# Query/key depthwise convolution accumulated in PSUM banks 5 to 7, with the front stage's PSUM bank and waits rearranged around it

A Trainium2 kernel in raw Bass, reviewed for correctness before it was run.

## The reference

~~~python
import numpy as np
import jax
import jax.numpy as jnp
def _softmax(x, axis=-1):
    return jax.nn.softmax(x, axis=axis)
def _gelu(x):
    return jax.nn.gelu(x, approximate=True)
def _silu(x):
    return jax.nn.silu(x)
def _sigmoid(x):
    return jax.nn.sigmoid(x)
def _layernorm(x, axis=-1, eps=1e-05):
    m = jnp.mean(x, axis=axis, keepdims=True)
    v = jnp.var(x, axis=axis, keepdims=True)
    return (x - m) / jnp.sqrt(v + eps)
def _scatter_add(tgt, idx, src, axis=0):
    return tgt.at[idx].add(src)
def _segment_sum(src, seg, n):
    return jax.ops.segment_sum(src, seg, n)
kernel_name = 'mk_conv_preact_d2_conv_nchw192_r2_d7508c'
def setup_inputs(seed: int=0):
    np.random.seed(seed)
    _w = jnp.asarray
    def _rec_inputs():
        import jax
        import jax.numpy as jnp
        _gk = jax.random.key(seed)
        x = -0.0005058 + 1 * jax.random.normal(jax.random.fold_in(_gk, 1), (8, 96, 48, 48), jnp.float32)
        return x
    x = _rec_inputs()
    def _L0_conv_setup():
        import jax, jax.numpy as jnp
        import numpy as np
        B, C, H, W = (8, 96, 48, 48)
        D_EXP = 192
        D_INNER = 192
        K = 4
        N = 16
        R = 12
        def selective_scan(u, delta, A, Bs, Cs, Dskip):
            uT = u.transpose(3, 0, 1, 2)
            dT = delta.transpose(3, 0, 1, 2)
            BT = Bs.transpose(3, 0, 1, 2)
            CT = Cs.transpose(3, 0, 1, 2)
            h0 = jnp.zeros((u.shape[0], K, u.shape[2], A.shape[-1]), u.dtype)
            def step(h, xs_t):
                d_t, u_t, B_t, C_t = xs_t
                dA = jnp.exp(d_t[..., None] * A)
                h = h * dA + (d_t * u_t)[..., None] * B_t[:, :, None, :]
                y = jnp.einsum('bkdn,bkn->bkd', h, C_t)
                return (h, y)
            _, ys = jax.lax.scan(step, h0, (dT, uT, BT, CT))
            ys = ys.transpose(1, 2, 3, 0)
            return ys + u * Dskip[None, :, :, None]
        key = jax.random.key(seed)
        ks = jax.random.split(key, 9)
        return {'x': jax.random.normal(ks[0], (B, C, H, W), jnp.float32), 'in_proj_w': jax.random.normal(ks[1], (2 * D_EXP, C), jnp.float32) * 0.02, 'conv_w': jax.random.normal(ks[2], (D_EXP, 1, 3, 3), jnp.float32) * 0.1, 'conv_b': jax.random.normal(ks[3], (D_EXP,), jnp.float32) * 0.02, 'x_proj_w': jax.random.normal(ks[4], (K, R + 2 * N, D_INNER), jnp.float32) * 0.05, 'dt_w': jax.random.normal(ks[5], (K, D_INNER, R), jnp.float32) * 0.1, 'dt_b': jax.random.normal(ks[6], (K, D_INNER), jnp.float32) * 0.1, 'A_logs': jax.random.uniform(ks[7], (K * D_INNER, N), jnp.float32, -1.0, 1.0), 'Ds': jnp.ones((K * D_INNER,), jnp.float32), 'ln_w': jnp.ones((D_INNER,), jnp.float32), 'ln_b': jnp.zeros((D_INNER,), jnp.float32), 'out_proj_w': jax.random.normal(ks[8], (C, D_EXP), jnp.float32) * 0.02}
    _L0_conv_all = _L0_conv_setup()
    _L0_conv_in = {k: v for k, v in _L0_conv_all.items() if k in ('in_proj_w', 'conv_w', 'conv_b', 'x_proj_w', 'dt_w', 'dt_b', 'A_logs', 'Ds', 'ln_w', 'ln_b', 'out_proj_w')}
    del _L0_conv_all
    def _L1_conv_setup():
        import jax, jax.numpy as jnp
        import numpy as np
        DIM = 96
        HEADS = 8
        HEAD_DIM = DIM // HEADS
        SCALE = HEAD_DIM ** (-0.5)
        H = W = 32
        EPS = 1e-12
        key = jax.random.key(seed)
        k1, k2, k3, k4 = jax.random.split(key, 4)
        x = jax.random.normal(k1, (1, DIM, H, W), jnp.float32)
        w_qkv = jax.random.normal(k2, (3 * DIM, DIM), jnp.float32) * 0.05
        w_dw = jax.random.normal(k3, (3 * DIM, 1, 3, 3), jnp.float32) * 0.05
        w_proj = jax.random.normal(k4, (DIM, DIM), jnp.float32) * 0.05
        return {'x': x, 'w_qkv': w_qkv, 'w_dw': w_dw, 'w_proj': w_proj}
    _L1_conv_all = _L1_conv_setup()
    _L1_conv_in = {k: v for k, v in _L1_conv_all.items() if k in ('w_qkv', 'w_dw', 'w_proj')}
    del _L1_conv_all
    return {'x': x, 'L0_conv_in_proj_w': _L0_conv_in['in_proj_w'], 'L0_conv_conv_w': _L0_conv_in['conv_w'], 'L0_conv_conv_b': _L0_conv_in['conv_b'], 'L0_conv_x_proj_w': _L0_conv_in['x_proj_w'], 'L0_conv_dt_w': _L0_conv_in['dt_w'], 'L0_conv_dt_b': _L0_conv_in['dt_b'], 'L0_conv_A_logs': _L0_conv_in['A_logs'], 'L0_conv_Ds': _L0_conv_in['Ds'], 'L0_conv_ln_w': _L0_conv_in['ln_w'], 'L0_conv_ln_b': _L0_conv_in['ln_b'], 'L0_conv_out_proj_w': _L0_conv_in['out_proj_w'], 'L1_conv_w_qkv': _L1_conv_in['w_qkv'], 'L1_conv_w_dw': _L1_conv_in['w_dw'], 'L1_conv_w_proj': _L1_conv_in['w_proj']}
def reference(x, L0_conv_in_proj_w, L0_conv_conv_w, L0_conv_conv_b, L0_conv_x_proj_w, L0_conv_dt_w, L0_conv_dt_b, L0_conv_A_logs, L0_conv_Ds, L0_conv_ln_w, L0_conv_ln_b, L0_conv_out_proj_w, L1_conv_w_qkv, L1_conv_w_dw, L1_conv_w_proj):
    import jax
    import jax.numpy as jnp
    def _L0_conv_ref(x, in_proj_w, conv_w, conv_b, x_proj_w, dt_w, dt_b, A_logs, Ds, ln_w, ln_b, out_proj_w):
        import jax, jax.numpy as jnp
        import numpy as np
        B, C, H, W = (8, 96, 48, 48)
        D_EXP = 192
        D_INNER = 192
        K = 4
        N = 16
        R = 12
        def selective_scan(u, delta, A, Bs, Cs, Dskip):
            uT = u.transpose(3, 0, 1, 2)
            dT = delta.transpose(3, 0, 1, 2)
            BT = Bs.transpose(3, 0, 1, 2)
            CT = Cs.transpose(3, 0, 1, 2)
            h0 = jnp.zeros((u.shape[0], K, u.shape[2], A.shape[-1]), u.dtype)
            def step(h, xs_t):
                d_t, u_t, B_t, C_t = xs_t
                dA = jnp.exp(d_t[..., None] * A)
                h = h * dA + (d_t * u_t)[..., None] * B_t[:, :, None, :]
                y = jnp.einsum('bkdn,bkn->bkd', h, C_t)
                return (h, y)
            _, ys = jax.lax.scan(step, h0, (dT, uT, BT, CT))
            ys = ys.transpose(1, 2, 3, 0)
            return ys + u * Dskip[None, :, :, None]
        xz = jnp.einsum('bchw,oc->bohw', x, in_proj_w)
        xx, z = jnp.split(xz, 2, axis=1)
        z1 = jax.nn.gelu(z, approximate=False)
        xx = jax.lax.conv_general_dilated(xx, conv_w, (1, 1), 'SAME', feature_group_count=D_EXP, dimension_numbers=('NCHW', 'OIHW', 'NCHW')) + conv_b[None, :, None, None]
        xx = jax.nn.gelu(xx, approximate=False)
        Bb, Dd, Hh, Ww = xx.shape
        L = Hh * Ww
        x_hw = xx.reshape(Bb, Dd, L)
        x_wh = xx.transpose(0, 1, 3, 2).reshape(Bb, Dd, L)
        xs = jnp.stack([x_hw, x_wh, x_hw[..., ::-1], x_wh[..., ::-1]], axis=1)
        x_dbl = jnp.einsum('bkdl,kcd->bkcl', xs, x_proj_w)
        dts, Bs_, Cs_ = jnp.split(x_dbl, [R, R + N], axis=2)
        dts = jnp.einsum('bkrl,kdr->bkdl', dts, dt_w)
        delta = jax.nn.softplus(dts + dt_b[None, :, :, None])
        A = -jnp.exp(A_logs).reshape(K, D_INNER, N)
        ys = selective_scan(xs, delta, A, Bs_, Cs_, Ds.reshape(K, D_INNER))
        ys = ys[:, 0:2] + ys[:, 2:4, :, ::-1]
        y = ys[:, 0] + ys[:, 1].reshape(Bb, Dd, Ww, Hh).transpose(0, 1, 3, 2).reshape(Bb, Dd, L)
        y = y.transpose(0, 2, 1)
        mu = y.mean(-1, keepdims=True)
        var = ((y - mu) ** 2).mean(-1, keepdims=True)
        y = (y - mu) / jnp.sqrt(var + 1e-05) * ln_w + ln_b
        y = y.reshape(Bb, Hh, Ww, Dd).transpose(0, 3, 1, 2)
        y = y * z1
        out = jnp.einsum('bdhw,cd->bchw', y, out_proj_w)
        return out
    def _L1_conv_ref(x, w_qkv, w_dw, w_proj):
        import jax, jax.numpy as jnp
        import numpy as np
        DIM = 96
        HEADS = 8
        HEAD_DIM = DIM // HEADS
        SCALE = HEAD_DIM ** (-0.5)
        H = W = 32
        EPS = 1e-12
        B, C, h, w = x.shape
        n = h * w
        qkv = jnp.einsum('oc,bchw->bohw', w_qkv, x)
        qkv = jax.lax.conv_general_dilated(qkv, w_dw, window_strides=(1, 1), padding='SAME', dimension_numbers=('NCHW', 'OIHW', 'NCHW'), feature_group_count=3 * C)
        q, k, v = jnp.split(qkv, 3, axis=1)
        def to_heads(t):
            return t.reshape(B, HEADS, HEAD_DIM, n).transpose(0, 1, 3, 2)
        q, k, v = (to_heads(q), to_heads(k), to_heads(v))
        q = q / jnp.maximum(jnp.linalg.norm(q, axis=-1, keepdims=True), EPS)
        k = k / jnp.maximum(jnp.linalg.norm(k, axis=-1, keepdims=True), EPS)
        attn = jax.nn.softmax(jnp.einsum('bhnd,bhmd->bhnm', q, k) * SCALE, axis=-1)
        out = jnp.einsum('bhnm,bhmd->bhnd', attn, v)
        out = out.transpose(0, 1, 3, 2).reshape(B, C, h, w)
        return jnp.einsum('oc,bchw->bohw', w_proj, out)
    def _gn(v, G=32, eps=1e-05):
        B_, C_, H_, W_ = v.shape
        g = v.reshape(B_, G, C_ // G, H_, W_)
        m = jnp.mean(g, axis=(2, 3, 4), keepdims=True)
        s = jnp.var(g, axis=(2, 3, 4), keepdims=True)
        return ((g - m) / jnp.sqrt(s + eps)).reshape(v.shape)
    def _ln_c(v, eps=1e-06):
        m = jnp.mean(v, axis=1, keepdims=True)
        s = jnp.var(v, axis=1, keepdims=True)
        return (v - m) / jnp.sqrt(s + eps)
    def _ln_t(v, eps=1e-05):
        m = jnp.mean(v, axis=-1, keepdims=True)
        s = jnp.var(v, axis=-1, keepdims=True)
        return (v - m) / jnp.sqrt(s + eps)
    def _to_tokens(v):
        B_, C_, H_, W_ = v.shape
        return v.reshape(B_, C_, H_ * W_).transpose(0, 2, 1)
    def _from_tokens(t, like):
        B_, C_, H_, W_ = like.shape
        return t.transpose(0, 2, 1).reshape(B_, C_, H_, W_)
    x = x + _L0_conv_ref(_gn(x), L0_conv_in_proj_w, L0_conv_conv_w, L0_conv_conv_b, L0_conv_x_proj_w, L0_conv_dt_w, L0_conv_dt_b, L0_conv_A_logs, L0_conv_Ds, L0_conv_ln_w, L0_conv_ln_b, L0_conv_out_proj_w)
    x = x + _L1_conv_ref(_gn(x), L1_conv_w_qkv, L1_conv_w_dw, L1_conv_w_proj)
    return x
_drawn_inputs = setup_inputs
def setup_inputs(seed=0):
    import zlib
    import numpy as np
    out = dict(_drawn_inputs(seed))
    spreads = {'L0_conv_Ds': (1.0, 0.6), 'L0_conv_ln_w': (1.0, 0.6), 'L0_conv_ln_b': (0.0, 0.8)}
    factors = {'L0_conv_conv_b': 6.095,
     'L0_conv_x_proj_w': 8.0,
     'L0_conv_dt_w': 28.148,
     'L0_conv_dt_b': 26.367,
     'L0_conv_A_logs': 8.0,
     'L1_conv_w_qkv': 8.0,
     'L1_conv_w_dw': 8.0,
     'L1_conv_w_proj': 8.0}
    for name, (base, spread) in spreads.items():
        noise = np.random.default_rng([zlib.crc32(name.encode()), seed]).standard_normal(out[name].shape)
        drawn = base * np.exp(spread * noise) if base else spread * noise
        out[name] = jnp.asarray(drawn.astype(out[name].dtype))
    for name, factor in factors.items():
        out[name] = (out[name] * factor).astype(out[name].dtype)
    return out
~~~

## The kernel before

This version passed the check below.

Parts that the change does not touch are left out, as marked.

~~~python
from contextlib import ExitStack
import numpy as np
import concourse.bass as bass
from concourse import mybir
F32 = mybir.dt.float32
BF16 = mybir.dt.bfloat16
ALU = mybir.AluOpType
ACT = mybir.ActivationFunctionType
C, H, W = 96, 48, 48
L = H * W
HL = L // 2
DI, DA, DB = 192, 128, 64
K, N, R = 4, 16, 12
PC = 384
NPC = L // PC
SC = 2 * PC
NG = DI // 32
TG = 4
SPT = L // SC
SPG = TG * SPT
DSTEPS = NG * SPG
BODY = 2 * SPG
NS = NG // 2
NT = NG * TG
YP = L // 16
HEADS, HD = 8, 12
HG = 4
MB = L // 128
TERMS = 9
KEY_DMAS = 3
KS_ORDER = (0, 2, 1, 3)
SPLIT = (1, 0)
NORMS = 4
DT_ROWS = {0: 0, 2: 32, 1: 64, 3: 96}
BC_ROWS = {1: 0, 3: 32, 0: 64, 2: 96}
SCALE = float(HD) ** -0.5
NEAR_1 = 2.0 ** -round(np.log2(L))
GN_EPS, LN_EPS, NORM_EPS = 1e-5, 1e-5, 1e-12
PADW = W + 2
PADL = (H + 2) * PADW
PAD2 = (H // 2 + 2) * PADW
RD, LEAD = 6, 5
LN_EXP_TABLES = "natural_log_exp_and_others"
DVE_CHAIN = 35
PIECES = MB * HG
PER_STEP = PIECES // BODY
STRETCHES = K * NS
FRONT = K * NS - NS
CHUNKS = NPC
XC = PC + 2 * W
FRONT_UNITS = tuple((3 + 3 * (c - 2) + i, c, part) for c in range(2, NPC) for i, part in enumerate(("gelu", "out")))
FRONT_SUMS = (4, 7, 10, 13)
PAD10 = 10 * PADW
COPY_O, DEN_MM, DEN_LN, DEN_EXP, DIVIDE, PROJ_MM, PROJ_EV, RESIDUAL = 1, 3, 3, 4, 5, 8, 8, 16
JOBS = 3
LOAD_JOB = (0, 5, 11)
JOB_START = (4, 9, 15)
ACT_STAGES = {"abs": 0, "relu": 0, "exp": 1, "ln": 1}
POOL_STAGES = {"add": 3, "times_u": 4, "u0": 5, "u_rest": 6, "u1": 7, "u2": 8}
ACT_JOBS = sorted((JOB_START[j] + t, j, i, n) for j in range(JOBS) for i, (n, t) in enumerate(ACT_STAGES.items()))
POOL_JOBS = sorted((JOB_START[j] + t, j, i, n) for j in range(JOBS) for i, (n, t) in enumerate(POOL_STAGES.items()))
NA, NP = len(ACT_JOBS), len(POOL_JOBS)
def place(jobs, j, name):
    return 1 + next(i for i, x in enumerate(jobs) if x[1] == j and x[3] == name)
LATE = 6
FIRST_KEYS = (3, 7, 10)
def step_scores(t, late=False):
    if late:
        return range(4 * max(t - LATE, 0), 4 * max(t + 1 - LATE, 0))
    return range(PER_STEP * t, PER_STEP * (t + 1))
def ring_slots(att, prev, prep, scan=True):
# ... lines 72 to 85 left out
RING = 7
SCAN_RING = 2
class Chain:
    def __init__(self, engine, sem, b, count):
        self.engine, self.sem, self.base, self.count, self.n = engine, sem, b * count, count, 0
    def mark(self, ins):
        ins.then_inc(self.sem, 1)
        self.n += 1
        return self.n
    def wait(self, n=None):
        self.engine.wait_ge(self.sem, self.base + (self.n if n is None else n))
    def link(self, ins):
        self.mark(ins)
        self.wait()
    def end(self):
        assert self.n == self.count, (self.n, self.count)
def build(nc, NB, a, out):
    ctx = ExitStack()
    with ctx:
        def sb(name, shape, dt=F32):
            return ctx.enter_context(nc.sbuf_tensor(name, shape, dt))
        def sem(name):
            return ctx.enter_context(nc.semaphore(name))
# ... lines 109 to 184 left out
        ps = ctx.enter_context(nc.psum_tensor("ps", [128, 8, 512], F32))
        BANK_Y, BANK_PV = 6, 7
        flat = ps[:, :, :].rearrange("p b c -> p (b c)")
        U0 = 2 * 512
        xn_dram = nc.dram_tensor("xn_scratch", [NB, C, L], F32).ap()
        u_dram = nc.dram_tensor("u_scratch", [NB, 2, DI, L], F32).ap()
        xd_dram = nc.dram_tensor("xd_scratch", [NB, 2, 128, L], F32).ap()
        part_dram = nc.dram_tensor("part_scratch", [2, NG, 3, 32, L], BF16).ap()
        delta_dram = nc.dram_tensor("delta_scratch", [2, DI, L], F32).ap()
        y_dram = nc.dram_tensor("y_scratch", [2, DI, L], F32).ap()
        qk_dram = nc.dram_tensor("qk_scratch", [2, HEADS, 3, HD, L], BF16).ap()
# ... lines 196 to 219 left out
        def rows(c):
            hf = c // (NPC // 2)
            return slice(64 * hf, 64 * hf + 64), piece(c % (NPC // 2))
        def square(ap):
            return ap.rearrange("p (h w) -> p h w", w=W)
        def swapped(ap):
            return ap.rearrange("p (h w) -> p w h", w=W)
        def window(pad, tap, n=H):
            dy, dx = divmod(tap, 3)
            return pad.rearrange("p (h w) -> p h w", w=PADW)[:, dy:dy + n, dx:dx + W]
        def pad_rows(pad, r, n=PC // W):
            return pad.rearrange("p (h w) -> p h w", w=PADW)[:, r:r + n, 1:1 + W]
        def at_least(engine, name, value):
# ... lines 233 to 244 left out
        def unit_products(act, b, units, fb, front_part):
            work, tmp, direct = units
            for n, (src, w, dst) in enumerate(work):
                i = n - direct
                if i >= 3:
                    act.wait_ge(s["tap_added"], b * 16 + i - 2)
                act.activation(dst if i < 0 else tmp[i % 3], src, ACT.Copy, scale=w).then_inc(s["tap_mult"], 1)
                if fb is not None:
                    for when, c, part in FRONT_UNITS:
                        if when == n:
                            front_part(fb, c, part)
        def unit_sums(pool, b, units, fb, transpose_chunk):
            work, tmp, direct = units
            for n, (_, _, dst) in enumerate(work):
# ... lines 259 to 262 left out
                if i >= direct:
                    pool.wait_ge(s["tap_added"], b * 16 + i - direct + 1)
                pool.tensor_tensor(dst, dst, tmp[i % 3], ALU.add).then_inc(s["tap_added"], 1)
                if fb is not None and n in FRONT_SUMS:
                    transpose_chunk(fb, 2 + FRONT_SUMS.index(n))
        def job_split(engine, kidx, q, j, name, first):
            BI = kidx * NS + q
            d, m = jobs_f[j % 2]
            P = jobs_p[j % 2]
# ... lines 272 to 295 left out
                own("u1")
                ins = engine.tensor_tensor(P[:, 2, :], m, P[:, 1, :], ALU.subtract)
            ins.then_inc(s["job_pool"], 1)
        def rep_third(j, kk, i):
            slot = j * (SPT + 1) + (i - kk) % (SPT + 1)
            return rep[:, slot * SC:(slot + 1) * SC]
        def chunk(kk, i):
            cc = SPT - 1 - i if KS_ORDER[kk] >= 2 else i
            return slice(cc * SC, (cc + 1) * SC)
        def u_slot(t, lo=0, hi=SC):
            return flat[:, U0 + t % 2 * 1024 + lo:U0 + t % 2 * 1024 + hi]
        odd_stage = [y_acc[:, L + i * PC:L + (i + 1) * PC] for i in range(3)]
        def even_count(fb):
            if isinstance(fb, int) and fb < 2:
                return 6 * fb
            return fb * 6 + 6
        def odd_count(fb):
            if isinstance(fb, int) and fb == 0:
                return 0
            return fb * 32 - 32
        def norms_done(fb):
            if isinstance(fb, int) and fb < 2:
                return 3 * fb + 1
            return fb + 3
        def stat_bank(fb):
            return 1 if isinstance(fb, int) and fb == 1 else 2
        def front_bank(fb):
            return 1 if isinstance(fb, int) and fb == 1 else BANK_Y
        loads = [(in_proj, "in_projT"), (conv_w[0], "conv_w_a"), (conv_w[1], "conv_w_b"),
                 (conv_bias[0], "conv_b_a"), (conv_bias[1], "conv_b_b"), (x_proj[0], "x_proj_a"),
                 (x_proj[1], "x_proj_b"), (dt_proj[0], "dt_proj_a"), (dt_proj[1], "dt_proj_b"),
                 (dt_bias[0], "dt_b_a"), (dt_bias[1], "dt_b_b"), (a_cols, "a_logs"), (skip[0], "ds_a"),
                 (skip[1], "ds_b"), (ln_w[0], "ln_w_a"), (ln_w[1], "ln_w_b"), (ln_b[0], "ln_b_a"),
                 (ln_b[1], "ln_b_b"), (out_proj[0], "out_proj_a"), (out_proj[1], "out_proj_b"),
                 (qkv_w, "qkv_wT"), (qkv_taps, "qkv_taps"), (proj_w, "proj_wT"),
                 (pick_channel, "pick_channel"), (sum_states, "sum_states"), (group_mean, "group_mean"),
                 (mean192, "mean192"), (head_ones, "head_ones"), (ident, "ident"), (pick_den, "pick_den")]
        W_LOADED = 16 * len(loads)
        def apart(engine):
            engine.sem_inc(passed[engine.engine], 1)
        def batches(engine, start, enter, directions, back, attention):
            start()
            enter(0)
            directions(0, None, True, 2)
            back(0, 2)
            with engine.Fori(1, NB - 2) as b:
                enter(b)
                directions(b, b - 1, True, b + 2)
                back(b, b + 2)
            enter(NB - 2)
            directions(NB - 2, NB - 3, True, None)
            back(NB - 2, None)
            enter(NB - 1)
            directions(NB - 1, NB - 2, False, None)
            back(NB - 1, None)
# ... lines 351 to 357 left out
        def _(sp):
            for dst, name in loads:
                sp.dma_start(dst[:, :], a[name]).then_inc(s["w_loaded"], 16)
            def load_st(kk, g):
                src = part_dram[kk % 2, g].rearrange("s d l -> (s d) l")
                sp.dma_start(st[g % 2], src).then_inc(st_loaded[g % 2], 16)
            def load_delta(kidx, kk, n):
                if n == DA // 8 * SPT:
# ... lines 366 to 389 left out
            def store_y(kk, q, j0, j1):
                for j in range(j0, j1):
                    rows8 = y_dram[kk // 2, 8 * 2 * TG * q:8 * 2 * TG * (q + 1), j * YP:(j + 1) * YP]
                    src = y_acc[8 * j:8 * j + 8, 2 * TG * YP * q:2 * TG * YP * (q + 1)]
                    sp.dma_start(rows8.rearrange("(t d) r -> d t r", d=8),
                                 src.rearrange("p (t r) -> p t r", r=YP)).then_inc(s["y_stored"], 16)
            def store_delta(kidx, kk, q, j):
                BI = kidx * NS + q
                sp.wait_ge(s["job_pool"], BI * NP + place(POOL_JOBS, j, "add"))
                d = jobs_f[j % 2][0]
                if j < 2:
                    sp.dma_start(delta_dram[kk % 2, 0:DA, (2 * q + j) * PC:(2 * q + j + 1) * PC], d)\
                      .then_inc(delta_stored[j], 16)
                else:
                    for hf in range(2):
                        sp.dma_start(delta_dram[kk % 2, DA:DI, hf * HL + q * PC:hf * HL + (q + 1) * PC],
                                     d[64 * hf:64 * hf + 64, :]).then_inc(delta_stored[0], 16)
            def store_job(kidx, kk, q, j):
                BI = kidx * NS + q
                sp.wait_ge(s["job_pool"], BI * NP + place(POOL_JOBS, j, "u2"))
                for g in range(4):
# ... lines 411 to 415 left out
                    dst = part_dram[kk % 2, group, :, :, col:col + PC].rearrange("r d l -> d r l")
                    sp.dma_start(dst, src).then_inc(part_stored[j % 2], 16)
            def load_job(b, kidx, k, q, j):
                BI = kidx * NS + q
# ... lines 420 to 432 left out
                else:
                    for hf in range(2):
                        cols = slice(hf * HL + q * PC, hf * HL + (q + 1) * PC)
                        sp.dma_start(job_d[:, piece(hf)], d_src[r:r + R, cols]).then_inc(job_loaded[j], 16)
                        sp.dma_start(job_u[64 * hf:64 * hf + 64, 0:PC], u_src[DA:DI, cols])\
                          .then_inc(job_loaded[j], 16)
            def front_step(fb, f, t):
# ... lines 440 to 450 left out
                elif f <= CHUNKS:
# ... lines 452 to 464 left out
                    if t == 23:
                        sp.wait_ge(s["f_xd"], fb * 12 + c + 1)
                        apart(sp)
                        sp.dma_start(of_batch(xd_dram, fb)[0, 0, :, piece(c)], xd_stage[:, :])\
                          .then_inc(s["f_xds"], 16)
                else:
# ... lines 471 to 480 left out
                    for i in range(3):
                        if t == 10 + 6 * i:
                            c = 3 * (f - CHUNKS - 1) + i
                            sp.wait_ge(s["f_xd"], fb * 12 + 6 + c + 1)
                            apart(sp)
                            sp.dma_start(of_batch(xd_dram, fb)[0, 1, :, piece(c)], xd_stage[:, :])\
                              .then_inc(s["f_xds"], 16)
            def load_chunk(fb, c):
# ... lines 489 to 491 left out
                src = of_batch(xn_dram, fb)[0, :, (8 * c - 1 + lo) * W:(8 * c - 1 + hi) * W]
                sp.dma_start(xc[:, lo * W:hi * W], src).then_inc(s["f_chunk"], 16)
            def first_chunk(fb):
                sp.wait_ge(s["f_xn"], (fb + 1) * 16)
# ... lines 496 to 504 left out
            def store_odd(fb, c):
                sp.wait_ge(s["f_xd"], fb * 12 + 6 + c + 1)
                apart(sp)
                sp.dma_start(of_batch(xd_dram, fb)[0, 1, :, piece(c)], odd_stage[c % 3]).then_inc(f_xo[c % 3], 16)
# ... lines 509 to 520 left out
            def load_keys(hg, c):
                src = qk_dram[1, hg * HG:(hg + 1) * HG, :, :, c * SC:(c + 1) * SC].rearrange("h r d l -> (r d) h l")
                for t in range(KEY_DMAS):
                    dst = k_parts[3 * t * HD:3 * (t + 1) * HD, :, c * SC:(c + 1) * SC]
                    sp.dma_start(dst, src).then_inc(ks_loaded[c], 16)
            def load_queries(i, t0=0, t1=TERMS):
                hg, n = divmod(i, NPC)
                for t in range(t0, t1):
                    src = qk_dram[0, hg * HG:(hg + 1) * HG, t // 3, :, piece(n)].rearrange("h d l -> d h l")
                    sp.dma_start(q_ring[t * HD:(t + 1) * HD, i % 2, :, :], src).then_inc(s["qs_loaded"], 16)
            def next_keys(ab, i, c):
                sp.wait_ge(s["s_done"], (ab * STRETCHES + i) * PIECES + (c + 1) * (PIECES // SPT))
                load_keys(1, c)
            def stretch(b, kk, q, ab, more):
# ... lines 535 to 545 left out
                for t in range(BODY):
# ... lines 547 to 592 left out
                    if t == JOB_START[1] + 12 and last and same:
                        BI = (kidx + 1) * NS + q
# ... lines 595 to 752 left out
        def _(pool):
            def front_step(fb, f, t):
# ... lines 755 to 768 left out
                if 2 <= f <= CHUNKS + 1 and t in (1, 2):
# ... lines 770 to 778 left out
                    else:
                        dst = ut_buf[1][0:64, :].rearrange("p (w h) -> p h w", h=H)[:, 8 * c:8 * c + 8, :]
                        pool.tensor_copy(dst, square(uc[1][:, :])[:, :, 0:24]).then_inc(s["f_ut"], 1)
            def transpose_chunk(fb, c):
                if c == 0:
# ... lines 784 to 793 left out
            def leftover(f, t, n):
                if t == DIVIDE:
                    pool.wait_ge(s["den_act"], f * 2)
                    pool.tensor_tensor(att_o, att_o, att_r, ALU.mult).then_inc(s["on_ready"], 1)
                if t == RESIDUAL:
                    pool.wait_ge(s["pj_ev"], f)
                    x = xres[:, bass.ds(n * PC, PC)]
                    pool.tensor_tensor(x, x, att_p, ALU.add).then_inc(s["xo_done"], 1)
            def last_leftover(ab):
                for t in (DIVIDE, RESIDUAL):
# ... lines 804 to 806 left out
            def directions(b, ab, more, fb):
                for kk in range(K):
                    kidx, inside = b * K + kk, ab is None
                    def stretch(q, first):
                        for t in range(BODY):
                            X = kidx * DSTEPS + q * BODY + t
# ... lines 813 to 818 left out
                            pool.tensor_tensor(hc[tile % 2][:, chunk(kk, v)], h_ring[t % 2], rep_third(1, kk, v),
                                               ALU.mult).then_inc(s["hc_ready"], 1)
                            if ab is not None and not (first and kk == 0):
                                leftover(ab * STRETCHES + kk * NS + q, t, chunk_before(kk, q, first))
# ... lines 823 to 855 left out
        def _(act):
# ... lines 857 to 862 left out
            def group_std(b):
                act.wait_ge(s["gn_var"], b + 1)
                act.activation(gn[:, 2:3], ps[0:C, 7, 1:2], ACT.Sqrt, bias=gn_eps[0:C, :]).then_inc(s["gn_std"], 1)
            def job_stage(kidx, k, q, j, name, bk, first):
                BI = kidx * NS + q
# ... lines 868 to 889 left out
            def front_step(fb, f, t):
# ... lines 891 to 898 left out
                if 1 <= f <= CHUNKS:
                    c, n = f - 1, fb * CHUNKS + f - 1
                    if t in (5, 7):
# ... lines 902 to 908 left out
                        dst = pads[i][:, :].rearrange("p (h w) -> p h w", w=PADW)[:, :, 1:1 + W]
                        act.copy(dst, square(ps[0:p, front_bank(fb), 0:XC])).then_inc(s["f_pad"], 1)
                    if t == 13:
                        act.wait_ge(s["f_conv"], 2 * n + 1)
# ... lines 913 to 930 left out
                if 2 <= f <= CHUNKS + 1 and t == 2:
# ... lines 932 to 934 left out
                    dst = ut_buf[1][64:128, :].rearrange("p (w h) -> p h w", h=H)[:, 8 * c:8 * c + 8, :]
                    act.copy(dst, square(uc[1][:, :])[:, :, 24:48]).then_inc(s["f_ut1"], 1)
                if f > CHUNKS:
                    for i in range(3):
                        if t == 7 + 6 * i:
                            project_out(fb, 3 * (f - 1) + i - 12)
            def front_pads(fb, c):
                n = fb * CHUNKS + c
                for i, p in ((0, 128), (1, 64)):
# ... lines 944 to 948 left out
                    dst = pads[i][:, :].rearrange("p (h w) -> p h w", w=PADW)[:, :, 1:1 + W]
                    act.copy(dst, square(ps[0:p, i, 0:XC])).then_inc(s["f_pad"], 1)
            def front_part(fb, c, part):
                n = fb * CHUNKS + c
# ... lines 953 to 978 left out
            def project_out(fb, i):
                act.wait_ge(s["f_xp"], fb * 12 + i + 1)
                apart(act)
                if i >= CHUNKS and not (isinstance(fb, int) and fb == 1):
                    c = i - CHUNKS
                    if not (isinstance(fb, int) and fb == 0 and c < 3):
                        act.wait_ge(f_xo[c % 3], odd_count(fb) + 16 * (c // 3))
                        apart(act)
                    act.copy(odd_stage[c % 3], bank(BANK_Y + c % 2)).then_inc(s["f_xd"], 1)
                    return
                at_least(act, "f_xds", (even_count(fb) + i) * 16)
                apart(act)
                act.copy(xd_stage[:, :], bank(front_bank(fb))).then_inc(s["f_xd"], 1)
            def stretch(b, kk, q, first, ab, more, scan=True):
                inside = ab is None
# ... lines 994 to 1057 left out
            def back(b, fb):
# ... lines 1059 to 1076 left out
                for c in range(NPC):
# ... lines 1078 to 1082 left out
                    act.activation(zg[c % 2][0], bank(j), ACT.Gelu)
                    act.activation(zg[c % 2][1][part, :], ps[part, j + 1, 0:PC], ACT.Gelu).then_inc(s["z_act"], 1)
                group_std(b)
                act.wait_ge(s["qkv_zero"], b + 1)
# ... lines 1087 to 1124 left out
        def _(dve):
# ... lines 1126 to 1130 left out
            dve.wait_ge(s["skip_summed"], 2)
            def group_norm(b, chain, x):
                for c in range(NPC):
                    ins = dve.bn_stats(stats[:, 6 * c:6 * c + 6], x[:, piece(c)])
# ... lines 1135 to 1140 left out
                dve.scalar_tensor_tensor(out=gn[:, 3:4], in0=gn[:, 1:2], scalar=gn[:, 1:2], in1=mv[:, 1:2],
                                         op0=ALU.mult, op1=ALU.add).then_inc(s["gn_dev"], 1)
                dve.wait_ge(s["gn_std"], b + 1)
                chain.link(dve.reciprocal(gn[:, 4:5], gn[:, 2:3]))
                dve.tensor_scalar(xn, x, gn[:, 0:1], gn[:, 4:5], ALU.subtract, ALU.mult)\
                   .then_inc(s["xn_ready"], 1)
            def front_step(fb, f, t):
                if f:
                    return
                if 3 <= t < 6:
                    if t == 3:
                        dve.wait_ge(s["f_loaded"], (fb + 1) * 16)
                        apart(dve)
                    for c in (2 * (t - 3), 2 * (t - 3) + 1):
                        dve.bn_stats(f_stats[:, 6 * c:6 * c + 6], xs[:, piece(c)]).then_inc(s["f_stat"], 1)
                if t == 6:
                    dve.wait_ge(s["f_stat"], fb * 7 + 6)
                    apart(dve)
                    dve.bn_aggr(f_mv[:, :], f_stats[:, :]).then_inc(s["f_stat"], 1)
                if t == 10:
                    dve.wait_ge(s["f_mean"], fb + 1)
                    apart(dve)
                    dve.tensor_copy(f_gn[:, 0:1], ps[0:C, stat_bank(fb), 0:1]).then_inc(s["f_dev"], 1)
                    dve.wait_ge(s["f_dev"], fb * 3 + 1)
                    apart(dve)
                    dve.tensor_tensor(f_gn[:, 1:2], f_mv[:, 0:1], f_gn[:, 0:1], ALU.subtract)\
                       .then_inc(s["f_dev"], 1)
                    dve.wait_ge(s["f_dev"], fb * 3 + 2)
                    apart(dve)
                    dve.scalar_tensor_tensor(out=f_gn[:, 3:4], in0=f_gn[:, 1:2], scalar=f_gn[:, 1:2],
                                             in1=f_mv[:, 1:2], op0=ALU.mult, op1=ALU.add)\
                       .then_inc(s["f_dev"], 1)
            def conv(chain, work, done):
                marks = {}
                for tap in range(9):
                    for j, (dst, pad, w) in enumerate(work):
                        if tap == 0:
                            ins = dve.tensor_scalar(square(dst), window(pad, 0), w[:, 0:1], None, ALU.mult)
                        else:
                            chain.wait(marks[j])
                            ins = dve.scalar_tensor_tensor(out=square(dst), in0=window(pad, tap),
                                                           scalar=w[:, tap:tap + 1], in1=square(dst),
                                                           op0=ALU.mult, op1=ALU.add)
                        if tap == 8 and j == len(work) - 1:
                            ins.then_inc(s[done], 1)
                        else:
                            marks[j] = chain.mark(ins)
                chain.wait()
            def mult_b(kidx, kk, q, t, first):
                if first and t < SPT:
                    dve.wait_ge(rep_loaded[0][t], 16 * (kidx + 1))
                dve.wait_ge(s["ubc"], kidx * DSTEPS + q * BODY + (t + 1))
                dve.tensor_tensor(u_slot(t), u_slot(t), rep_third(0, kk, t % SPT), ALU.mult)\
                   .then_inc(s["b_ready"], 1)
            def scan_chunk(kidx, kk, q, t, first):
                X = kidx * DSTEPS + q * BODY + t
                back = KS_ORDER[kk] >= 2
                dve.wait_ge(s["da_ready"], X + 1)
                if not (first and t < 2):
                    dve.wait_ge(s["hc_ready"], X - 1)
                if not (first and t == 0):
                    dve.wait_ge(s["h_ready"], X)
                dve.wait_ge(s["b_ready"], X + 1)
                init = 0.0
                if t % SPT:
                    prev = h_ring[(t + 1) % 2]
                    init = prev[:, 0:1] if back else prev[:, SC - 1:SC]
                o, d0, d1 = h_ring[t % 2], da_ring[t % RD], u_slot(t)
                if back:
                    o, d0, d1 = o[:, ::-1], d0[:, ::-1], d1[:, ::-1]
                dve.tensor_tensor_scan(o, d0, d1, init, ALU.mult, ALU.add).then_inc(s["h_ready"], 1)
            def y_evacuate(kidx, q, T, add, parts_of=None):
                if parts_of is not None:
                    dve.wait_ge(s["q_stored"], (parts_of + 1) * 48)
                dve.wait_ge(s["hc_used"], kidx * NT + q * (2 * TG) + (T + 1))
                dst = y_acc[:, bass.ds(q * (2 * TG * YP) + T * YP, YP)]
                if add:
                    dve.tensor_tensor(dst, bank(BANK_Y, n=YP), dst, ALU.add).then_inc(s["y_ev"], 1)
                else:
                    dve.tensor_copy(dst, bank(BANK_Y, n=YP)).then_inc(s["y_ev"], 1)
            def leftover(f, t):
                if t == COPY_O:
# ... lines 1223 to 1269 left out
            def back(b, fb):
# ... lines 1271 to 1281 left out
                for t in range(2):
                    chain.wait(marks[t])
                    ins = dve.scalar_tensor_tensor(out=y[t], in0=u[t], scalar=skip_sum[t][:, :], in1=y[t],
                                                   op0=ALU.mult, op1=ALU.add)
# ... lines 1286 to 1297 left out
                for c in range(NPC):
# ... lines 1299 to 1309 left out
                    if c:
                        dve.wait_ge(s["o_mm"], b * NPC + c)
                        x = xres[:, piece(c - 1)]
                        dve.tensor_tensor(x, x, bank((c - 1) % 2, C), ALU.add).then_inc(s["o_ev"], 1)
                dve.wait_ge(s["o_mm"], (b + 1) * NPC)
                x = xres[:, piece(NPC - 1)]
                dve.tensor_tensor(x, x, bank((NPC - 1) % 2, C), ALU.add).then_inc(s["o_ev"], 1)
                dve.wait_ge(s["o_ev"], (b + 1) * NPC)
                group_norm(b, chain, xres[:, :])
# ... lines 1319 to 1321 left out
                for n in range(NORMS + 1):
# ... lines 1323 to 1329 left out
                    if n:
                        dve.wait_ge(s["n_rt"], b * NORMS + n)
                        x = qkv[SPLIT[(n - 1) // 2]][:, ((n - 1) % 2) * HL:((n - 1) % 2 + 1) * HL]
                        dve.tensor_tensor(x, x, nrt[(n - 1) % 2], ALU.mult).then_inc(s["n_mul"], 1)
                dve.wait_ge(s["n_mul"], (b + 1) * NORMS)
                if fb is not None:
                    dve.wait_ge(s["f_xd"], (fb + 1) * 12)
                dve.memset(bank(BANK_PV), 0.0).then_inc(s["pv_zero"], 1)
                def values(j):
                    m0, m1 = 4 * j, min(4 * j + 4, MB)
                    dve.wait_ge(s["v_tr"], b * 5 + j + 1)
                    src = ps[:, 5 - j, 0:(m1 - m0) * C].rearrange("p (m d) -> p m d", d=HD)
                    dve.tensor_copy(v_cols[:, m0 * HEADS:m1 * HEADS, 0:HD], src).then_inc(s["v_ev"], 1)
                for o, t in enumerate(SPLIT):
                    dve.wait_ge(s["a_s1"], b * 2 + o + 1)
# ... lines 1345 to 1362 left out
        def _(pe):
# ... lines 1364 to 1372 left out
            def front_step(fb, f, t):
# ... lines 1374 to 1383 left out
                elif f <= CHUNKS:
                    c, n = f - 1, fb * CHUNKS + f - 1
                    if t == 4:
# ... lines 1387 to 1391 left out
                        else:
                            pe.wait_ge(s["f_xd"], fb * 12 + c)
                        pe.matmul(bank(front_bank(fb), n=XC), in_proj[:, 0:DA], xc[:, :], start=True, stop=True)\
                          .then_inc(s["f_in"], 1)
# ... lines 1396 to 1417 left out
            def odd_projection(fb, c):
# ... lines 1419 to 1421 left out
                inside = isinstance(fb, int) and fb == 1
                pe.wait_ge(s["f_xd"], fb * 12 + 6 + (c if inside else max(c - 1, 0)))
                bk = front_bank(fb) if inside else BANK_Y + c % 2
                part = slice(64 * (c // 3), 64 * (c // 3) + 64)
# ... lines 1426 to 1437 left out
            def front_chunk(fb, c):
# ... lines 1439 to 1452 left out
                else:
                    pe.wait_ge(s["f_xd"], fb * 12 + c)
                pe.matmul(bank(BANK_Y), x_proj[0][:, 0:128], uc[0][:, :], start=True, stop=False)
                pe.matmul(bank(BANK_Y), x_proj[1][0:64, 0:128], uc[1][:, :], start=False, stop=True)\
# ... lines 1457 to 1471 left out
            def broadcast_u(kidx, kk, q, t, first):
                X = kidx * DSTEPS + q * BODY + t
# ... lines 1474 to 1476 left out
                pe.matmul(u_slot(t, 0, 512), pick(t), src[:, 0:512], start=True, stop=True)
                pe.matmul(u_slot(t, 512, SC), pick(t), src[:, 512:SC], start=True, stop=True).then_inc(s["ubc"], 1)
            def sum_tile(kidx, q, T, i, first=False):
                if i == 0:
# ... lines 1481 to 1514 left out
            def stretch(b, kk, q, first, ab, more, scan=True):
# ... lines 1516 to 1523 left out
                BI = (kidx + 1) * NS + q if prep else None
# ... lines 1525 to 1607 left out
                if ab is not None:
                    project(1, f, 1)
            def start():
                front_step(0, 0, 9)
                front_step(0, 0, 13)
                first_chunks(0, CHUNKS)
                for c in range(CHUNKS):
                    odd_projection(0, c)
                for q in range(NS):
                    for j in range(JOBS):
                        if j == 2:
                            pe.wait_ge(s["job_act"], q * NA + place(ACT_JOBS, 0, "relu"))
                        elif q:
                            pe.wait_ge(s["job_act"], q * NA)
                        job(0, KS_ORDER[0], j, q, 4 + j % 2)
            def directions(b, ab, more, fb):
                for kk in range(K):
                    stretches(pe, lambda q, first: stretch(b, kk, q, first, ab, more))
                    for n in range(8 * TG - 6, 8 * TG):
                        sum_tile(b * K + kk, NS - 1, n // 4, n % 4)
                last_leftover(ab, fb)
            def back(b, fb):
                if not (isinstance(b, int) and b == 0):
                    pe.wait_ge(s["pj_ev"], b * STRETCHES)
                if fb is not None:
                    first_chunks(fb, 2)
                    pe.wait_ge(s["f_pad"], 2 * (fb * CHUNKS + 3))
                pe.wait_ge(s["y_summed"], b + 1)
                def over_channels(dst, w, x, c):
                    part, cols = rows(c)
                    pe.matmul(dst, w[0], x[0], start=True, stop=False)
                    return pe.matmul(dst, w[1][part, :], x[1], start=False, stop=True)
                for c in range(NPC + 1):
                    if c < NPC:
                        if c >= 2:
                            pe.wait_ge(s["ln_cent"], b * NPC + c - 1)
                        part, cols = rows(c)
                        over_channels(bank(c % 2), (mean192[:, :], mean192), (y[0][:, piece(c)], y[1][part, cols]),
                                      c).then_inc(s["ln_mean"], 1)
                    if c:
                        pe.wait_ge(s["ln_sq"], b * NPC + c)
                        if c >= 3:
                            pe.wait_ge(s["ln_log"], b * NPC + c - 2)
                        j = (c - 1) % 2
                        part, _ = rows(c - 1)
                        over_channels(bank(2 + j), (mean192[:, :], mean192), (sq[j][0], sq[j][1][part, :]), c - 1)\
                            .then_inc(s["ln_var"], 1)
                pe.wait_ge(s["ln_cent"], (b + 1) * NPC)
                pe.wait_ge(s["xn_loaded"], 16 * (b + 1))
                for c in range(NPC + 1):
                    if c < NPC:
                        if c >= 2:
                            pe.wait_ge(s["z_act"], b * NPC + c - 1)
                        else:
                            pe.wait_ge(s["ln_log"], (b + 1) * NPC)
                        part, _ = rows(c)
                        j = 2 + 2 * (c % 2)
                        pe.matmul(bank(j), in_proj[:, DI:DI + DA], xn[:, piece(c)], start=True, stop=True)
                        pe.matmul(ps[part, j + 1, 0:PC], in_proj[:, DI + DA:2 * DI], xn[:, piece(c)],
                                  start=True, stop=True).then_inc(s["z_mm"], 1)
                    if c:
                        pe.wait_ge(s["g_ready"], b * NPC + c)
                        if c >= 3:
                            pe.wait_ge(s["o_ev"], b * NPC + c - 2)
                        part, cols = rows(c - 1)
                        over_channels(bank((c - 1) % 2, C), (out_proj[0][:, :], out_proj[1]),
                                      (y[0][:, piece(c - 1)], y[1][part, cols]), c - 1).then_inc(s["o_mm"], 1)
                group_stats(b)
                for c in range(NPC):
                    if c >= 2:
                        pe.wait_ge(s["qkv_ev"], b * NPC + c - 1)
                    for t in range(3):
                        ins = pe.matmul(bank(3 * (c % 2) + t, C), qkv_w[:, t * C:(t + 1) * C], xn[:, piece(c)],
                                        start=True, stop=True)
                    ins.then_inc(s["qkv_mm"], 1)
                if fb is not None:
                    pe.wait_ge(s["qkv_ev"], (b + 1) * NPC)
                    for c in range(2, CHUNKS):
                        front_chunk(fb, c)
                for n in range(NORMS):
                    pe.wait_ge(s["n_sq"], b * NORMS + n + 1)
                    if n >= 2:
                        pe.wait_ge(s["n_max"], b * NORMS + n - 1)
                    for i in range(3):
                        ins = pe.matmul(bank(3 * (n % 2) + i, C), head_ones[:, :], nsq[n % 2][:, piece(i)],
                                        start=True, stop=True)
                    ins.then_inc(s["n_ss"], 1)
                    if fb is not None and n:
                        for c in (2 * n - 2, 2 * n - 1):
                            odd_projection(fb, c)
                pe.wait_ge(s["n_max"], (b + 1) * NORMS)
                pe.wait_ge(s["tap_added"], (b + 1) * 16)
                for j in range(5):
                    for m in range(4 * j, min(4 * j + 4, MB)):
                        col = (m % 4) * C
                        ins = pe.transpose(ps[:, 5 - j, col:col + C], qkv[2][:, m * 128:(m + 1) * 128],
                                           ident[:, :])
                    ins.then_inc(s["v_tr"], 1)
                pe.wait_ge(s["v_ev"], (b + 1) * 5)
                pe.wait_ge(s["v_ones"], b + 1)
                pe.wait_ge(s["pv_zero"], b + 1)
            def attention(ab):
                for kk in range(K):
                    stretches(pe, lambda q, first: stretch(None, kk, q, first, ab, False, False))
                last_leftover(ab, None)
            batches(pe, start, lambda b: None, directions, back, attention)
def kernel(**inputs):
    import ml_dtypes
    import numpy as np
# ... lines 1717 to 1719 left out
    NB = x.shape[0]
# ... lines 1721 to 1774 left out
    aps = {n[3:]: nc.dram_tensor(n, v.shape, mybir.dt.from_np(v.dtype), kind="ExternalInput").ap()
           for n, v in arrays.items()}
    out = nc.dram_tensor("out", (NB, C, L), F32, kind="ExternalOutput").ap()
# ... lines 1778 to 1781 left out
~~~

## The change

The nine-tap depthwise convolution on the Vector engine used to keep its running sum in SBUF. It now works on half an image at a time and holds the sum in PSUM banks 5 to 7, writing the SBUF destination only on the last tap. For every batch except batch 1, `front_bank` now gives bank 4, to make room. The PE gets two extra waits on `f_xd`, so bank 4 is drained before the gate and norm matmuls reuse it. `DVE_CHAIN` rises to match the longer chain of linked instructions.

~~~diff
--- before.py
+++ after.py
@@ -40,9 +40,9 @@
 PADL = (H + 2) * PADW
 PAD2 = (H // 2 + 2) * PADW
 RD, LEAD = 6, 5
 LN_EXP_TABLES = "natural_log_exp_and_others"
-DVE_CHAIN = 35
+DVE_CHAIN = 53
 PIECES = MB * HG
 PER_STEP = PIECES // BODY
 STRETCHES = K * NS
 FRONT = K * NS - NS
@@ -319,9 +319,9 @@
             return fb + 3
         def stat_bank(fb):
             return 1 if isinstance(fb, int) and fb == 1 else 2
         def front_bank(fb):
-            return 1 if isinstance(fb, int) and fb == 1 else BANK_Y
+            return 1 if isinstance(fb, int) and fb == 1 else 4
         loads = [(in_proj, "in_projT"), (conv_w[0], "conv_w_a"), (conv_w[1], "conv_w_b"),
                  (conv_bias[0], "conv_b_a"), (conv_bias[1], "conv_b_b"), (x_proj[0], "x_proj_a"),
                  (x_proj[1], "x_proj_b"), (dt_proj[0], "dt_proj_a"), (dt_proj[1], "dt_proj_b"),
                  (dt_bias[0], "dt_b_a"), (dt_bias[1], "dt_b_b"), (a_cols, "a_logs"), (skip[0], "ds_a"),
@@ -1170,23 +1170,25 @@
                     dve.scalar_tensor_tensor(out=f_gn[:, 3:4], in0=f_gn[:, 1:2], scalar=f_gn[:, 1:2],
                                              in1=f_mv[:, 1:2], op0=ALU.mult, op1=ALU.add)\
                        .then_inc(s["f_dev"], 1)
             def conv(chain, work, done):
-                marks = {}
-                for tap in range(9):
-                    for j, (dst, pad, w) in enumerate(work):
-                        if tap == 0:
-                            ins = dve.tensor_scalar(square(dst), window(pad, 0), w[:, 0:1], None, ALU.mult)
-                        else:
-                            chain.wait(marks[j])
-                            ins = dve.scalar_tensor_tensor(out=square(dst), in0=window(pad, tap),
-                                                           scalar=w[:, tap:tap + 1], in1=square(dst),
-                                                           op0=ALU.mult, op1=ALU.add)
-                        if tap == 8 and j == len(work) - 1:
-                            ins.then_inc(s[done], 1)
-                        else:
-                            marks[j] = chain.mark(ins)
-                chain.wait()
+                acc = ps[0:C, 5:8, 0:PC].rearrange("p a (h w) -> p a h w", w=W)
+                for j, (dst, pad, w) in enumerate(work):
+                    for hf in range(2):
+                        half_rows = slice(hf * (H // 2), (hf + 1) * (H // 2))
+                        for tap in range(9):
+                            src = window(pad, tap)[:, half_rows, :].rearrange("p (a h) w -> p a h w", a=3)
+                            to = acc if tap < 8 else \
+                                square(dst)[:, half_rows, :].rearrange("p (a h) w -> p a h w", a=3)
+                            if tap == 0:
+                                ins = dve.tensor_scalar(to, src, w[:, 0:1], None, ALU.mult)
+                            else:
+                                ins = dve.scalar_tensor_tensor(out=to, in0=src, scalar=w[:, tap:tap + 1], in1=acc,
+                                                               op0=ALU.mult, op1=ALU.add)
+                            if (j, hf, tap) == (len(work) - 1, 1, 8):
+                                ins.then_inc(s[done], 1)
+                            else:
+                                chain.link(ins)
             def mult_b(kidx, kk, q, t, first):
                 if first and t < SPT:
                     dve.wait_ge(rep_loaded[0][t], 16 * (kidx + 1))
                 dve.wait_ge(s["ubc"], kidx * DSTEPS + q * BODY + (t + 1))
@@ -1631,8 +1633,9 @@
                     pe.wait_ge(s["pj_ev"], b * STRETCHES)
                 if fb is not None:
                     first_chunks(fb, 2)
                     pe.wait_ge(s["f_pad"], 2 * (fb * CHUNKS + 3))
+                    pe.wait_ge(s["f_xd"], fb * 12 + 2)
                 pe.wait_ge(s["y_summed"], b + 1)
                 def over_channels(dst, w, x, c):
                     part, cols = rows(c)
                     pe.matmul(dst, w[0], x[0], start=True, stop=False)
@@ -1685,8 +1688,10 @@
                     for c in range(2, CHUNKS):
                         front_chunk(fb, c)
                 for n in range(NORMS):
                     pe.wait_ge(s["n_sq"], b * NORMS + n + 1)
+                    if fb is not None and n == 1:
+                        pe.wait_ge(s["f_xd"], fb * 12 + 6)
                     if n >= 2:
                         pe.wait_ge(s["n_max"], b * NORMS + n - 1)
                     for i in range(3):
                         ins = pe.matmul(bank(3 * (n % 2) + i, C), head_ones[:, :], nsq[n % 2][:, piece(i)],
~~~

## The check

The check is the build for the chip, then a run in the instruction-level simulator with its race detector on. The run must end, and the outputs must be finite and agree with the reference within bounds. The ways it can end:

A. it passes
B. a data race: two accesses to the same memory (SBUF, PSUM or DRAM) that nothing orders, a PSUM bank conflict among them
C. a semaphore race: a wait that different increments can meet, or an increment or clear that is not ordered with a wait and can change what the wait sees
D. deadlock or hang: instructions wait on each other for ever, whether the build finds the cycle, the simulator stops, or the run times out
E. NaN or inf turns up in an output or on the way
F. wrong values: finite, but they differ from the reference by more than the check allows
G. a read of memory that was never written or still holds another tile's data, or an access out of bounds
H. the build refuses the kernel: no space, an operand or instruction that the hardware rules do not allow, or a check of the builder such as low-precision accumulation
I. the chip stops the program with an error

## The review, before the run

**Front projection bank (least trusted).** `front_bank(fb)` now returns 4 for every batch except `fb == 1`. Its consumer for even projections is on ScalarE: `act.copy(xd_stage[:, :], bank(front_bank(fb)))` in `project_out`.

The producer outside the scan is the PE's `front_chunk`. It still names its bank directly: `pe.matmul(bank(BANK_Y), x_proj[0][:, 0:128], uc[0][:, :], start=True, stop=False)`, and the second half of the accumulation does the same. `BANK_Y` is still 6. The diff has no hunk there, and the line offset stays +2 from the `conv` hunk to the `back` hunk, so nothing hidden changed. The two banks used to be equal; now PE writes bank 6 and ACT reads bank 4.

Non-inside batches do take this path. `even_count` has cases for batch 0 and for later batches, and the odd branch of `project_out` returns early only for `i >= CHUNKS`. The semaphores `f_xp` and `f_xd` still pair up, so nothing stalls.

**First occurrence.** In `start()`, batch 0 runs `first_chunks(0, CHUNKS)`:
- Group statistics use `stat_bank(0)`, which is 2.
- The input projection is drained from banks 0 and 1 (`ps[0:p, i, 0:XC]`).
- The front convolution's bank is in omitted lines, but the new layout makes sense only if it stays below 4.
- The first visible writer of bank 4 is `job(0, KS_ORDER[0], j, q, 4 + j % 2)`, which comes after all projections.

So ACT's first copy reads 128 x 384 words of bank 4 that nothing has written. The simulator holds NaN there. It goes to `xd_stage`, then `xd_dram`, then the step sizes, B and C of two scan directions.

**Later occurrence.** In `back(b, fb)`, `front_chunk` for chunks 2 to 5 starts after `qkv_ev`. The DVE convolution holds its accumulator in `ps[0:C, 5:8, 0:PC]` over the same interval. PE's writes to bank 6 have no visible order against it. That is a race and a bank conflict, and it would overwrite convolution sums. It comes after the batch 0 read.

**New PE waits.** `f_xd >= fb*12 + 2` follows `first_chunks(fb, 2)` and would protect bank 4 from the gate matmuls at `2 + 2*(c%2)`. `f_xd >= fb*12 + 6` at `n == 1` would protect it from norm banks 3 to 5. `odd_projection(fb, 0)` already needs 6 at that point, so the wait only moves ahead of one norm group. A hang would need ACT to place norm work before its front parts, which is unlikely. Both waits guard a bank that the producer does not use.

**Chain count.** The old convolution made 2 x 9 - 1 = 17 marks; the new one makes 2 x 2 x 9 - 1 = 35. The difference of 18 takes 35 to 53, matching `DVE_CHAIN`. The final instruction increments only `s[done]`, as before.

**Accumulator ordering.** Every tap except the last goes through `chain.link`, so each read of `acc` waits for its write. Tap 0 of the next half waits for the previous tap 8. Safe.

**Shapes.** 24 rows split as 3 x 8, and 8 x 48 = 384 = PC, which fits a 512-word bank. Patterns have three free dimensions. Only `in1` is in PSUM, which respects the limit of one PSUM tensor input that the Trainium skill's "PSUM — Partial Sum Buffer" page gives. Partitions 0 to 95 match.

**Other users of banks 5 to 7.** Group statistics in bank 7 are read before `xn_ready`. QKV results in bank 5 are drained before the convolution's inputs exist. Odd projections in 6 and 7 and the norm matmul in bank 5 come after `n_sq >= b*NORMS + 2`, which needs finished convolution output. The `BANK_PV` memset follows DVE's own waits on `n_ss`, which comes behind `qkv_conv`, and, with a front batch, on `f_xd >= (fb + 1) * 12`. Safe.

**Numerics.** The tap order is unchanged and the sum is fp32. Safe.

The cause is a read of unwritten PSUM. The simulator's fill makes it most likely to show as NaN, though it could be reported as an uninitialised read. If NaN is tested only at the outputs, the later race would surface first.

A 3%, B 19%, C 1%, D 4%, E 46%, F 6%, G 17%, H 3%, I 1%

Forecast: E.

## The result

The version read memory that it had not written, or went out of bounds.

~~~text
RuntimeError: Attempt to read data for psum tensor ps (id: 1) accessed memory that's uninitialized
~~~

## The repair

A later version passed the same check. Against the failing version:

~~~diff
--- before.py
+++ after.py
@@ -1448,20 +1448,20 @@
                                         window(pads[i][:, :], tap, 8), start=(tap == 0), stop=(tap == 8))
                     ins.then_inc(s["f_conv"], 1)
                 if c + 1 < CHUNKS:
                     front_in(fb, c + 1)
                 pe.wait_ge(s["f_gelu"], 2 * n + 2)
                 if c == 0:
                     pe.wait_ge(s["f_std"], (fb + 1) * 2)
                 else:
                     pe.wait_ge(s["f_xd"], fb * 12 + c)
-                pe.matmul(bank(BANK_Y), x_proj[0][:, 0:128], uc[0][:, :], start=True, stop=False)
-                pe.matmul(bank(BANK_Y), x_proj[1][0:64, 0:128], uc[1][:, :], start=False, stop=True)\
+                pe.matmul(bank(front_bank(fb)), x_proj[0][:, 0:128], uc[0][:, :], start=True, stop=False)
+                pe.matmul(bank(front_bank(fb)), x_proj[1][0:64, 0:128], uc[1][:, :], start=False, stop=True)\
                   .then_inc(s["f_xp"], 1)
             def first_chunks(fb, chunks):
                 front_in(fb, 0)
                 for c in range(chunks):
                     front_chunk(fb, c)
             def conv_taps(fb, i, tap0):
                 p = (128, 64)[i]
                 for tap in range(tap0, min(tap0 + 2, 9)):
                     ins = pe.matmul(square(bank(front_bank(fb), p)), conv_w[i][:, tap * p:(tap + 1) * p],
~~~

## Why

**The fault.** The change redefines the front stage's bank: `return 1 if isinstance(fb, int) and fb == 1 else 4`. Before, the last value was `BANK_Y`, which is 6.

The reader of the even projections follows the helper: `act.copy(xd_stage[:, :], bank(front_bank(fb)))` in `project_out`. The writer outside the scan does not. `front_chunk` still says `pe.matmul(bank(BANK_Y), x_proj[0][:, 0:128], uc[0][:, :], start=True, stop=False)`, followed by the accumulating half into the same bank. For every batch except `fb == 1`, PE therefore fills bank 6 and ScalarE reads bank 4.

**Order of events in batch 0.**
- `start()` calls `first_chunks(0, CHUNKS)`, which runs `front_chunk(0, c)` for each chunk.
- For chunk 0, PE writes bank 6 and increments `f_xp`.
- ScalarE's `act.wait_ge(s["f_xp"], fb * 12 + i + 1)` is then met, and it copies bank 4.
- PE cannot have filled bank 4 from `job` by then. Its projection for chunk 1 waits for `f_xd >= fb * 12 + c`, which is 1, and only that first copy raises `f_xd` to 1. `job(0, KS_ORDER[0], j, q, 4 + j % 2)` comes after all six chunks and the odd projections.

The other visible front uses in `start()` before that copy are bank 2 for the statistics and banks 0 and 1 for the input projection. The copy therefore meets words that nothing has written, and the simulator stops: `Attempt to read data for psum tensor ps (id: 1) accessed memory that's uninitialized`. The semaphores do not expose the mismatch, because `f_xp` and `f_xd` count instructions and know nothing of banks.

**The repair.** Both `x_proj` matmuls in `front_chunk` now write `bank(front_bank(fb))`. Writer and reader share one expression again, so the copy receives the projection it waited for. This cures the cause; it does not merely initialise bank 4. The diff contains nothing else, and the repaired version passed.

The repair also removes a second consequence, which the failing run stopped too early to reach. In `back`, `front_chunk(fb, c)` for chunks 2 to 5 could have written bank 6 while the Vector engine kept `acc = ps[0:C, 5:8, 0:PC]` there, with no visible order between the two. In the repaired code PE writes bank 4, outside that range. How the failing version would have failed there is not run.

**Lines with nothing to do with it.** These parts are unchanged in the version that passed, so that run clears them:
- the convolution in PSUM;
- `DVE_CHAIN = 53`;
- the waits `fb * 12 + 2` and `fb * 12 + 6`. Once the projection really lands in bank 4, they keep the gate and norm matmuls from overwriting it before ScalarE has drained it.

**Not settled.** The message names neither the instruction nor the bank. The first copy in batch 0 follows from the code order, and the two-line repair supports it. The destination of the convolution matmuls inside `front_chunk` is on a line left out above.

## On a chip

Yes, it would do harm: the skill's PSUM page says a bank keeps what earlier work left, and reads 0.0 in a fresh process, so ScalarE would copy zeros or stale numbers from bank 4 into the scan's inputs, with no error for that read. The same page says that PE and Vector accesses overlapping in one bank and quadrant raise `PSUM_COLLISION`, which the writes to bank 6 during the convolution could trigger. This rests on that page and the code; no chip run is shown.

## The review in hindsight

The review named the cause and the place: writer on `BANK_Y`, reader on `front_bank(fb)`, first met in batch 0 before `job` writes bank 4. The deciding step was to follow the redefined helper to its ScalarE use and then look for the matching PE write, which still named its bank directly.

It chose E and gave G only 17%. The step that went wrong is "The simulator's fill makes it most likely to show as NaN". It took as most likely that the read would be let through and the fill value noticed later, though it allowed that the read "could be reported as an uninitialised read". The review's own trace already ended in a read of words nobody had written, which is case G by its wording and comes before any NaN can reach an output. The fallback "If NaN is tested only at the outputs, the later race would surface first" rests on the same assumption; the run stopped at the read itself.

Its checks of the chain count, the accumulator's ordering and the two new waits hold, since the repaired version keeps all of them and passed.

## What to carry to other kernels

When a helper that names a buffer or bank gets a new value, list every writer and every reader of that buffer and check that each goes through the helper; a constant that used to equal it is the likely leftover. Semaphore counts that still pair up prove nothing about this, because they do not carry the address. When a trace ends in a read of PSUM that nothing has written, expect this simulator to stop at that read, ahead of any NaN or race further on; do not expect a chip to report it.
